# A change to a kernel

A Trainium2 kernel in raw Bass. Each change is traced through the code before it is run; then its result is given, and at the end why.

## The inputs

The reference program's inputs, by name, type and shape:

~~~text
x: float32 [1250, 1024]
src: int32 [20000]
dst: int32 [20000]
L0_gnn_W: float32 [1024, 1024]
L0_gnn_b: float32 [1024]
L0_mix_Wq: float32 [1024, 1024]
L0_mix_bq: float32 [1024]
L0_mix_Wk: float32 [1024, 1024]
L0_mix_bk: float32 [1024]
L0_mix_Wv: float32 [1024, 1024]
L0_mix_bv: float32 [1024]
L0_mix_Wo: float32 [1024, 1024]
L0_mix_bo: float32 [1024]
L0_mix_P: float32 [16, 64, 64]
L0_ffn_Wg: float32 [8, 1024, 128]
L0_ffn_Wu: float32 [8, 1024, 128]
L0_ffn_Wd: float32 [8, 128, 1024]
L0_ffn_Wr: float32 [1024, 8]
L0_ffn_temperature: float32 [1]
~~~

## The kernel

This version passes the check below. Parts that the changes do not touch are left out, as marked.

~~~python
from contextlib import ExitStack
import concourse.bass as bass
import numpy as np
from concourse import mybir
F32 = mybir.dt.float32
F32R = mybir.dt.float32r
F16 = mybir.dt.float16
I32 = mybir.dt.int32
ALU = mybir.AluOpType
ACT = mybir.ActivationFunctionType
AX_X = mybir.AxisListType.X
RMAX = bass.bass_isa.ReduceOp.max
P = 128
N = 1250
D = 1024
NT = (N + P - 1) // P
NP = NT * P
NL = NT // 2
KC = D // P
W = D // 2
# ... lines 21 to 29 stand in the diff
PIECE = 1024
NPIECE = 2 * KC * W // PIECE
# ... lines 32 to 36 left out
KB = 1024
BASE = 16512
OFF_A = BASE
OFF_B = OFF_A + 80 * KB
OFF_E = OFF_A + 64 * KB
OFF_AF = OFF_B + 64 * KB
OFF_AH = OFF_AF + 8 * KB
OFF_AL = OFF_AH + 8 * KB
# ... lines 45 to 50 left out
def gps_layer(nc, x, src, dst, wk_nat, wq_nat, pbd, bk_col, bq_col, wv_pan, bv, wh_pan, bh, wo_t, bo,
              wgu_pan, wd_pan, wr_t, temp, out):
    ctx = ExitStack()
    with ctx:
        def at(name, shape, dt, off):
            return nc.alloc_sbuf_tensor_at(name, shape, dt, offset=off)
        def sem(name):
            return ctx.enter_context(nc.semaphore(name))
        def dram(name, shape, dt=F32):
            return nc.dram_tensor(name, shape, dt, kind="Internal").ap()
        xnT_d = dram("xnT_d", [NT, P, D])
# ... lines 62 to 68 left out
        chi_d = dram("chi_d", [NT, P, NP])
        clo_d = dram("clo_d", [NT, P, NP])
# ... lines 71 to 85 left out
        def sm(name, cols, dt=F32, size=4):
# ... lines 87 to 89 left out
        ident = sm("ident", P)
# ... lines 91 to 100 left out
        flag = sm("flag", 1, I32)
        ones = sm("ones", 1)
        assert small[0] <= 229368
        kvT = at("kvT", [P, 4, P], F32, OFF_TB + 2 * KB)
# ... lines 105 to 111 stand in the diff
                tensors.append(at(name, shape, dt, start))
# ... lines 113 to 132 stand in the diff
        route_s = at("route_s", [P, 2, NT], F32, OFF_TB + 7 * KB)
        r_s, r_none = (route_s[:, k, :] for k in range(2))
        ps = nc.alloc_psum_tensor("ps", [P, 8 * BANK], F32)
        def bank(b, n=BANK):
            return ps[:, b * BANK:b * BANK + n]
        in_x = [sem(f"in_x{k}") for k in range(4)]
        in_fold = sem("in_fold")
# ... lines 140 to 145 stand in the diff
        fb_st = [sem(f"fb_st{p}") for p in range(2)]
# ... lines 147 to 151 left out
        tp_out = sem("tp_out")
# ... lines 153 to 168 stand in the diff
        act_in = [sem(f"act_in{p}") for p in range(2)]
# ... lines 170 to 177 left out
        out_ready = sem("out_ready")
# ... lines 179 to 212 left out
        FIRST = {"kv0": NPIECE // 2, "kv1": NPIECE // 2}
# ... lines 214 to 222 left out
        def before(name, names=JOBS):
# ... lines 224 to 228 left out
        FOLD_BANK = (0, 3)
# ... lines 230 to 246 stand in the diff
                front(t + 1, 1 - p, i + p)
# ... lines 248 to 251 left out
            back(NT - 2, 0, NL - 1)
# ... lines 253 to 259 stand in the diff
                sp.dma_start(actF[:, p, :], source[t]).then_inc(act_in[p], 16)
            def load_bias(parts, v_before):
# ... lines 262 to 264 left out
                for k, part in enumerate(parts):
                    sp.dma_start(bias[:, k * n:(k + 1) * n], part.to_broadcast([P, n])).then_inc(bias_in, 16)
# ... lines 267 to 278 left out
            for t in range(NT):
# ... lines 280 to 282 left out
                if t == NT - 2:
                    sp.wait_ge(edge_step, EDGE_STEPS)
                    for p in range(2):
                        sp.wait_ge(tr_st[p], 16 * 2)
                        sp.dma_start(actF[:, p, :], xnT_d[p]).then_inc(act_in[p], 16)
                sp.wait_ge(tp_out, 2 * t + 4)
                sp.dma_start(xnT_d[t], outT[:, t % 2, :]).then_inc(tr_st[t % 2], 16)
            for p in range(2):
                sp.wait_ge(tr_st[p], 16 * (1 + NL))
# ... lines 292 to 316 stand in the diff
                            sp.wait_ge(out_ready, 2 * (vm + g - 1))
                        elif hf:
                            sp.wait_ge(out_ready, 2 * (V["m0"] + 4))
# ... lines 320 to 425 left out
            for p in range(2):
# ... lines 427 to 446 stand in the diff
                def load(k, p):
                    source = first if k < half else second
                    at = k % half * PIECE
                    pool.dma_start(stage[:, p, :], source[:, at:at + PIECE]).then_inc(stg_in[p], 16)
                if n0 + k0:
                    pool.wait_ge(pan_lo, n0 + k0)
                for k in range(k0, k0 + 2):
                    load(k, k % 2)
                for k in range(k0, NPIECE):
                    p = k % 2
                    at = slice(k * PIECE, (k + 1) * PIECE)
                    pool.wait_ge(pan_hi, n0 + k + 1)
                    pool.tensor_tensor(lo[:, at], stage[:, p, :], hi[:, at].bitcast(F32),
                                       ALU.subtract).then_inc(pan_lo, 1)
# ... lines 461 to 466 stand in the diff
                for k in range(NPIECE):
                    at = slice(k * PIECE, (k + 1) * PIECE)
                    pool.wait_ge(pan_hi, n0 + k + 1)
                    pool.tensor_tensor(lo[:, at], staged(name, k), hi[:, at].bitcast(F32),
                                       ALU.subtract).then_inc(pan_lo, 1)
            qf = qfold_d.rearrange("h q k n -> h q (k n)")
            for n in range(2 * KC):
                pool.wait_ge(fold_out, n + 1)
# ... lines 475 to 484 stand in the diff
            pool.wait_ge(out_ready, 2 * V["m0"])
# ... lines 486 to 488 left out
            pool.wait_ge(out_ready, 2 * V["m1"])
# ... lines 490 to 496 left out
        def _(act):
# ... lines 498 to 512 left out
            def fold_evac(n):
# ... lines 514 to 523 left out
                if k < 4:
# ... lines 525 to 528 left out
                    row = fold[0:1, k % 2, :]
                    act.activation(row, source[0:1, :], ACT.Copy).then_inc(fold_out, 1)
                    act.wait_ge(fold_out, n + 1)
# ... lines 532 to 539 stand in the diff
                    act.wait_ge(fold_out, n + 1)
                    act.dma_start(qfold_d[m // KC, :, m % KC, :], qfold[:, m % 4, :]).then_inc(fold_st[m % 4], 16)
            def split(u, p, k):
                act.wait_ge(act_in[p], 16 * k + 16)
                act.wait_ge(act_used, u + 1)
                act.activation(actH[:, p, :], actF[:, p, :], ACT.Copy).then_inc(act_hi, 1)
# ... lines 546 to 569 left out
            for k in range(4):
# ... lines 571 to 582 stand in the diff
                    act.wait_ge(kb_ready, t + hf * NT + 1)
# ... lines 584 to 593 stand in the diff
                    split_next(name, 1, 1, 0)
                    features(1, 1)
# ... lines 596 to 700 left out
            for t, p, i in tiles(act, 0, NL - 1):
                split_next("d", t, p, i)
            split_next("d", NT - 2, 0, NL - 1)
# ... lines 704 to 710 stand in the diff
                dve.wait_ge(act_in[p], 16 * k + 16)
                dve.wait_ge(act_hi, u + 1)
                dve.tensor_tensor(actL[:, p, :], actF[:, p, :], actH[:, p, :].bitcast(F32), ALU.subtract)\
                   .then_inc(act_lo, 1)
# ... lines 715 to 741 left out
            def edge(ins):
                ins.then_inc(edge_step, 1)
                es[0] += 1
                dve.wait_ge(edge_step, es[0])
# ... lines 746 to 764 left out
            def ln1(t):
                if t + 1 < NT:
                    ln1_stats(t + 1)
                ln1_normalise(t)
            ln1_stats(0)
            for t in range(4):
# ... lines 771 to 828 stand in the diff
# ... lines 829 to 831 left out
                def kv_tile(t, p, i, split_too=True):
                    if split_too:
                        split_next(name, t, p, i)
                    dve.wait_ge(kv_used, t + hf * NT + 1)
                    dve.wait_ge(out_ready, 2 * t + 2 * V[name] + 1)
                    dve.tensor_tensor(tokA[:, p, 0:W], bank(2 * p), bias[:, 0:W], ALU.add).then_inc(kb_ready, 1)
                    dve.wait_ge(out_ready, 2 * t + 2 * V[name] + 2)
# ... lines 839 to 853 stand in the diff
                    kv_tile(1, 1, 0)
                    for t, p, i in tiles(dve, 1, NL):
                        kv_tile(t, p, i)
                dve.wait_ge(kv_used, (hf + 1) * NT + 2)
                for k in range(2):
                    own = slice(k * HD, (k + 1) * HD)
# ... lines 860 to 866 stand in the diff
                    dve.tensor_reduce(degi[:, 0:1], bank(CNT, NT), AX_X, ALU.max).then_inc(dg_max, 1)
                    dve.wait_ge(dg_sqrt, 1)
                    dve.reciprocal(dtmp[:, 2, :], dtmp[:, 1, :]).then_inc(dg, 1)
# ... lines 870 to 1027 left out
            def d_tile(t, p, i):
                dve.wait_ge(x1b_in[p], 16 * i + 16)
                for h in range(2):
                    dve.wait_ge(out_ready, 2 * t + 2 * V["d"] + h + 1)
                    cols = slice(h * W, (h + 1) * W)
                    last = dve.tensor_tensor(tokA[:, p, cols], bank(2 * p + h), tokA[:, p, cols], ALU.add)
                last.then_inc(out_free, 1)
# ... lines 1035 to 1038 left out
            d_tile(NT - 2, 0, NL - 1)
# ... lines 1040 to 1057 stand in the diff
                last.then_inc(tp_ready, 1)
            def fold(n):
                target = bank(FOLD_BANK[n % 2])
# ... lines 1061 to 1066 left out
                for g in range(4):
# ... lines 1068 to 1073 left out
                    mm = pe.matmul(target[0:1 if biases else P, g * P:(g + 1) * P], left, right, start=True,
                                   stop=True)
                mm.then_inc(fold_mm, 1)
# ... lines 1077 to 1115 stand in the diff
                pe.wait_ge(act_lo, u + 1)
                pe.wait_ge(out_free, v + 1)
                for h in range(2):
                    target = bank(2 * p + h)
                    for kc in range(KC):
                        ah = actH[:, p, kc * P:(kc + 1) * P]
                        al = actL[:, p, kc * P:(kc + 1) * P]
                        pe.matmul(target, ah, hi[:, h, kc, :], start=(kc == 0), stop=False)
                        mm = pe.matmul(target, ah, lo[:, h, kc, :], start=False, stop=False)
# ... lines 1125 to 1135 stand in the diff
                    piece = before(name) + (h * KC + kc) // 2
                    if kc % 2 == 0 and (h or name not in FIRST):
                        pe.wait_ge(pan_lo, piece + 1)
                        pe.wait_ge(pan_hi, piece + 1)
                    for p in range(2):
# ... lines 1141 to 1144 left out
                        target = bank(2 * p + h)
# ... lines 1146 to 1148 left out
                        mm = pe.matmul(target, ah, lo[:, h, kc, :], start=False, stop=False)
                        if h == 1 and kc == KC - 1:
                            mm.then_inc(act_used, 1)
# ... lines 1152 to 1157 stand in the diff
                    pe.wait_ge(k_ready, t + hf * NT + 1)
                    pe.wait_ge(out_free, t + V[name] + 3)
                    for g in range(4):
                        mm = pe.matmul(bank(4)[:, g * P:(g + 1) * P], tokA[:, p, W + g * P:W + (g + 1) * P],
# ... lines 1162 to 1188 stand in the diff
                    v, p = V[f"m{hf}"] + g, g % 2
                    pe.wait_ge(wo_in[p], 16 * (2 * hf + g // 2 + 1))
                    pe.wait_ge(out_free, v + 1)
                    for h in range(2):
# ... lines 1193 to 1202 stand in the diff
                    pe.wait_ge(q_relu, 4 + 2 * t + h + 1)
# ... lines 1204 to 1314 left out
~~~

## The check

Each version is built for the chip and then run in the instruction-level simulator with its race detector on. The run must end, and the outputs must be finite and agree with the reference within bounds. A version can fail by a data race, a semaphore race, a deadlock, NaN or inf, wrong values, a read of memory that it has not written, or a refusal by the build. The simulator fills memory that was never written with NaN and refuses most reads of bytes that still belong to an earlier tile.

## Change 1, to the kernel above

~~~diff
--- before.py
+++ after.py
@@ -21,9 +21,16 @@
 BANK = 512
 HD = 64
 E_EDGES = 20000
-GROUP = 4
-NGRP = (E_EDGES + GROUP * P - 1) // (GROUP * P)
-NCH = GROUP * NGRP
+NCH = (E_EDGES + 4 * P - 1) // (4 * P) * 4
+WIN = 32
+NWIN = NP // WIN
+SRCG = NP // 4
+NCHX = NCH + WIN
+RING = 26
+SHIFT = SRCG - WIN
+SHARE = [25, 11, 8, 7, 6, 6, 5, 5, 5, 5] + [4] * 7 + [3] * 22 + [1]
+ORDER = list(range(NWIN - 1, -1, -1))
+SEEN = [sum(SHARE[w] for w in ORDER[:s]) for s in range(NWIN + 1)]
 NEXP = 8
 XH = NEXP // 2
 EPS = 1e-5
@@ -105,7 +112,7 @@
         w_s = [at(f"w_s{k}", [P, 4, D], F32, (OFF_A, OFF_B)[k // 2] + (16 + 32 * (k % 2)) * KB) for k in range(4)]
         xin = at("xin", [P, 4, D], F32, OFF_AL)
         pbd_s = at("pbd_s", [P, KC, P], F32, OFF_BIAS)
-        size = {F32: 4, I32: 4, F16: 2}
+        size = {F32: 4, F32R: 4, I32: 4, F16: 2}
         def lay_out(items, start, stop):
             tensors = []
             for name, shape, dt in items:
@@ -113,20 +120,27 @@
                 start += (int(np.prod(shape[1:])) * size[dt] + 31) // 32 * 32
             assert start <= stop
             return tensors
-        srcI, dstI, ge, inT, ones16, pres, up, down, prod, rngF = lay_out((
-            ("srcI", [P, NCH], I32), ("dstI", [P, NCH], I32), ("ge", [P, NT + 1, NCH], F16),
-            ("inT", [P, NT, NCH], F16), ("ones16", [P, 2], F16), ("pres", [1, NT, NGRP], F16),
-            ("up", [1, NT, NGRP], F16), ("down", [1, NT, NGRP], F16), ("prod", [1, NT, NGRP], F16),
-            ("rngF", [1, NT, 2], F32)), OFF_AF, OFF_AL)
+        srcI, dstI, d5I, d31I, d5F, d31F, srcF, srcG, dmin, cmin, cmax, cin, cx, row4 = lay_out((
+            ("srcI", [P, NCH], I32), ("dstI", [P, NCH], I32), ("d5I", [P, NCH], I32), ("d31I", [P, NCH], I32),
+            ("d5F", [P, NCH], F32), ("d31F", [P, NCH], F32), ("srcF", [P, NCH], F32), ("srcG", [P, NCH], F32),
+            ("dmin", [P, NCH], F32), ("cmin", [P, 2], F32), ("cmax", [P, 2], F32), ("cin", [P, 2, NWIN], F32),
+            ("cx", [P, 2, 2, NWIN], F32), ("row4", [1, 3, NWIN], F32)), OFF_AF, OFF_AH)
         qfold = at("qfold", [P, 4, W], F32, OFF_AH)
-        dstHot, iota, srcF, dstF, id16, zero16, acc, rowid, rng, bkq, dtmp, fold, lnw = lay_out((
-            ("dstHot", [P, GROUP, P], F16), ("iota", [P, NP], F16),
-            ("srcF", [P, NCH], F32), ("dstF", [P, NCH], F32), ("id16", [P, P], F16), ("zero16", [P, P], F16),
-            ("acc", [P, NP], F32), ("rowid", [P, NT], F32), ("rng", [1, NT, 2], I32), ("bkq", [P, 2 * KC], F32),
-            ("dtmp", [P, 4, NT], F32), ("fold", [P, 2, W], F32), ("lnw", [P, 2, 20], F32)), OFF_E, OFF_B)
-        c0 = at("c0", [P, NP], F32R, OFF_B + 16 * KB)
-        c1 = at("c1", [P, NP], F32R, OFF_B + 21 * KB)
-        srcHot = at("srcHot", [P, GROUP, NP], F16, OFF_B + 48 * KB)
+        (iota, iotaW, key1, key2, id16, idq, shifted, qmask, rowid, chunk, first2, share, rng, bkq, dtmp, fold, lnw,
+         rest1, rest2, acc) = lay_out((
+            ("iota", [P, SRCG], F16), ("iotaW", [P, NWIN], F32),
+            ("key1", [P, NCHX], F32), ("key2", [P, NCHX], F32), ("id16", [P, P], F16), ("idq", [P, 4, P], F16),
+            ("shifted", [P, SHIFT + 3 * WIN + SRCG], F16), ("qmask", [P, 4], F32), ("rowid", [P, NT], F32),
+            ("chunk", [P, 2, 2], F32), ("first2", [NWIN, 2], F32), ("share", [1, NWIN], F32),
+            ("rng", [1, 3, NWIN], I32), ("bkq", [P, 2 * KC], F32),
+            ("dtmp", [P, 4, NT], F32), ("fold", [P, 2, W], F32), ("lnw", [P, 2, 20], F32),
+            ("rest1", [P, 2, P], F16), ("rest2", [P, 2, SRCG], F16), ("acc", [P, SRCG], F32)), OFF_E, OFF_B)
+        hot2e, cw0, cw1 = lay_out((("hot2e", [P, RING // 2, SRCG], F16), ("cw0", [P, 3, SRCG], F32R),
+                                   ("cw1", [P, 3, SRCG], F32R)), OFF_B + 16 * KB, OFF_B + 32 * KB)
+        hot2o, hot1 = lay_out((
+            ("hot2o", [P, RING // 2, SRCG], F16), ("hot1", [P, RING, P], F16)),
+            OFF_B + 48 * KB, OFF_B + 64 * KB)
+        hot2 = (hot2e, hot2o)
         late = at("late", [P, 4, PIECE], F32, OFF_E)
         route_t = at("route_t", [P, 9, NT * NEXP], F32, OFF_TB + 4 * KB)
         r_inh, r_dist, r_zone, r_w, r_fb, r_c, r_eq, r_rank, r_mask = (route_t[:, k, :] for k in range(9))
@@ -140,6 +154,7 @@
         in_edges = sem("in_edges")
         in_small = sem("in_small")
         consts = sem("consts")
+        ident_ok = sem("ident_ok")
         fold_mm = sem("fold_mm")
         fold_out = sem("fold_out")
         fold_lo = sem("fold_lo")
@@ -153,16 +168,18 @@
         tr_st = [sem(f"tr_st{p}") for p in range(2)]
         in_w = [sem(f"in_w{k}") for k in range(4)]
         edge_step = sem("edge_step")
-        pres_mm = sem("pres_mm")
+        range_mm = sem("range_mm")
         hot_ready = sem("hot_ready")
         hot_used = sem("hot_used")
+        rest_ready = [sem(f"rest_ready{p}") for p in range(2)]
+        rest_used = [sem(f"rest_used{p}") for p in range(2)]
         cnt_ready = sem("cnt_ready")
-        cnt_free = sem("cnt_free")
+        acc_step = sem("acc_step")
         deg_done = sem("deg_done")
         chi_out = sem("chi_out")
         clo_out = sem("clo_out")
-        chi_st = sem("chi_st")
-        clo_st = sem("clo_st")
+        chi_st = [sem(f"chi_st{k}") for k in range(3)]
+        clo_st = [sem(f"clo_st{k}") for k in range(3)]
         dg = sem("dg")
         dg_sqrt = sem("dg_sqrt")
         dg_max = sem("dg_max")
@@ -230,17 +247,22 @@
         CNT = 5
         NFOLD = 4 * KC + 4
         FOLD_START = (0, 0, 0, 5, 10, 15, 20, 26, 31, 36, 36)
-        PRES_BANK = (1, 2, 4, 5)
-        EDGE_STEPS = 2 + (NT + 1) + 1 + 1 + len(PRES_BANK) + 1 + 4 + 4
+        EDGE_CONV = 7
+        EDGE_IN = 14 + 4 + 8
+        EDGE_PAIR = EDGE_IN + 2
+        EDGE_STEPS = EDGE_PAIR + 4
+        CONSTS = 13 + 5 + len(set(SHARE))
+        def window_bank(s):
+            return bank(5 + s % 3, SRCG)
+        def stored(s, sems):
+            return sems[s % 3], 16 * (s // 3 + 1)
         block = ctx.enter_context(nc.Block())
         def tiles(eng, first=0, last=NL):
             with eng.Fori(first, last) as i:
                 for p in range(2):
                     yield 2 * i + p, p, i
-        def group_range(eng, t):
-            at_t = rng[:].rearrange("a t c -> a (t c)")
-            return (eng.value_load(at_t[0:1, bass.ds(2 * t, 1)], min_val=0, max_val=NGRP - 1),
-                    eng.value_load(at_t[0:1, bass.ds(2 * t + 1, 1)], min_val=1, max_val=NGRP))
+        def range_of(eng, row, w, low, high):
+            return eng.value_load(rng[0:1, row, w:w + 1], min_val=low, max_val=high)
         def staggered(eng, front, back, extra=None):
             front(0, 0, 0)
             for t, p, i in tiles(eng, 0, NL - 1):
@@ -253,7 +275,7 @@
             back(NT - 1, 1, NL - 1)
         @block.sync
         def _(sp):
-            for s in (*tr_st, chi_st, clo_st):
+            for s in tr_st:
                 sp.sem_inc(s, 16)
             def load_act(source, t, u, p):
                 sp.wait_ge(act_lo, u - 1)
@@ -292,25 +314,31 @@
             for p in range(2):
                 sp.wait_ge(fb_st[p], 16 * 2)
             sp.wait_ge(fold_mm, NFOLD)
-            def store_counts(t):
-                sp.wait_ge(chi_out, t + 1)
-                sp.dma_start(chi_d[t], c0[:].bitcast(F32)).then_inc(chi_st, 16)
-                sp.wait_ge(clo_out, t + 1)
-                sp.dma_start(clo_d[t], c1[:].bitcast(F32)).then_inc(clo_st, 16)
+            def store_window(s):
+                t, k = ORDER[s] // 4, ORDER[s] % 4 * WIN
+                for c, done, sems, target in ((cw0, chi_out, chi_st, chi_d), (cw1, clo_out, clo_st, clo_d)):
+                    sp.wait_ge(done, s + 1)
+                    sp.dma_start(target[t][k:k + WIN, :].rearrange("j (g c) -> g j c", g=4),
+                                 c[:, s % 3, :].bitcast(F32)).then_inc(sems[s % 3], 16)
             for hf in range(2):
                 u0, vm = U[f"kv{hf}"], V[f"m{hf}"]
                 load_bias([fbias_d[0:1, hf * W:(hf + 1) * W], bv[:, hf * W:(hf + 1) * W]], V["kv1"] if hf else 0)
                 if hf == 0:
                     for g in range(2):
                         sp.dma_start(woP[:, g, :], wo_t[g]).then_inc(wo_in[g], 16)
-                for t, p, i in tiles(sp, 0, NL - 1):
-                    load_act(xnT_d, t + 2, t + u0 + 2, p)
-                    if hf == 0:
-                        store_counts(t)
-                for t in range(2):
-                    load_act(xnT_d, t, u0 + NT + t, t)
-                    if hf == 0:
-                        store_counts(NT - 2 + t)
+                if hf == 0:
+                    for u in (2, 3):
+                        load_act(xnT_d, u, u, u % 2)
+                    for s in range(NWIN):
+                        u = s // 4 + 3 if s % 4 == 1 else 4
+                        if s == 8 or s % 4 == 1 and 5 <= u <= NT + 1:
+                            load_act(xnT_d, u % NT, u, u % 2)
+                        store_window(s)
+                else:
+                    for t, p, i in tiles(sp, 0, NL - 1):
+                        load_act(xnT_d, t + 2, t + u0 + 2, p)
+                    for t in range(2):
+                        load_act(xnT_d, t, u0 + NT + t, t)
                 for g in range(4 + 1):
                     if 2 * (1 - hf) <= g < 4:
                         if g >= 2:
@@ -427,20 +455,45 @@
                 sp.wait_ge(o_st[p], 16 * NL)
         @block.gpsimd
         def _(pool):
-            for m in (ident, id16, zero16, acc):
-                pool.memset(m[:], 0.0).then_inc(consts, 1)
-            for m in (ones16, ones):
-                pool.memset(m[:], 1.0).then_inc(consts, 1)
-            for m, pattern, base, channel in ((iota, [[1, NP]], 0, 0), (rowid, [[P, NT]], 0, 1),
-                                              (up, [[0, NT], [1, NGRP]], 1, 0),
-                                              (down, [[0, NT], [-1, NGRP]], NGRP, 0)):
-                pool.iota(m[:], pattern, base=base, channel_multiplier=channel,
-                          allow_small_or_imprecise_dtypes=True).then_inc(consts, 1)
-            pool.wait_ge(consts, 10)
+            for m in (ident, id16):
+                pool.memset(m[:], 0.0).then_inc(ident_ok, 1)
+            for m, value in ((idq, 0.0), (shifted, 0.0), (acc, 0.0), (qmask, 1.0), (key1, -1.0), (key2, -1.0),
+                             (cmin, 1000.0), (cmax, -1.0), (ones, 1.0)):
+                pool.memset(m[:], value).then_inc(consts, 1)
+            pool.wait_ge(ident_ok, 2)
             for m in (ident, id16):
                 pool.affine_select(out=m[:], in_=m[:], compare_op=ALU.not_equal, fill=1.0, base=0,
-                                   pattern=[[-1, P]], channel_multiplier=1).then_inc(consts, 1)
-            def load_pair(name, first, second):
+                                   pattern=[[-1, P]], channel_multiplier=1).then_inc(ident_ok, 1)
+            pool.wait_ge(consts, 9)
+            pool.wait_ge(ident_ok, 4)
+            pool.affine_select(out=shifted[:], in_=shifted[:], compare_op=ALU.not_equal, fill=1.0, base=SHIFT,
+                               pattern=[[-1, SHIFT + 3 * WIN + SRCG]], channel_multiplier=1).then_inc(consts, 1)
+            pool.affine_select(out=qmask[:], in_=qmask[:], compare_op=ALU.is_ge, fill=0.0, base=0,
+                               pattern=[[-WIN, 4]], channel_multiplier=1).then_inc(consts, 1)
+            pool.wait_ge(consts, 11)
+            pool.affine_select(out=qmask[:], in_=qmask[:], compare_op=ALU.is_ge, fill=0.0, base=WIN - 1,
+                               pattern=[[WIN, 4]], channel_multiplier=-1).then_inc(consts, 1)
+            pool.wait_ge(consts, 12)
+            pool.tensor_tensor(idq[:], id16[:].unsqueeze(1).to_broadcast([P, 4, P]),
+                               qmask[:].unsqueeze(2).to_broadcast([P, 4, P]), ALU.mult).then_inc(consts, 1)
+            for m, pattern, base, channel in ((iota[:], [[1, SRCG]], 0, 0), (iotaW[:], [[1, NWIN]], 0, 0),
+                                              (rowid[:], [[P, NT]], 0, 1), (chunk[:, :, 0], [[P, 2]], -1000, 1),
+                                              (chunk[:, :, 1], [[P, 2]], 1, 1)):
+                pool.iota(m, pattern, base=base, channel_multiplier=channel,
+                          allow_small_or_imprecise_dtypes=True).then_inc(consts, 1)
+            w = 0
+            for n in sorted(set(SHARE), reverse=True):
+                pool.memset(share[:, w:w + SHARE.count(n)], float(n)).then_inc(consts, 1)
+                w += SHARE.count(n)
+            def add_window(s):
+                if s:
+                    pool.wait_ge(acc_step, 2 * s)
+                pool.wait_ge(chi_out, s + 1)
+                pool.tensor_tensor(acc[:], acc[:], cw0[:, s % 3, :].bitcast(F32), ALU.add).then_inc(acc_step, 1)
+                pool.wait_ge(acc_step, 2 * s + 1)
+                pool.wait_ge(clo_out, s + 1)
+                pool.tensor_tensor(acc[:], acc[:], cw1[:, s % 3, :].bitcast(F32), ALU.add).then_inc(acc_step, 1)
+            def load_pair(name, first, second, after=None):
                 n0, k0 = before(name), FIRST.get(name, 0)
                 half = NPIECE // 2
                 hi, lo = (m[:].rearrange("q a k n -> q (a k n)") for m in PANELS[name])
@@ -461,6 +514,8 @@
                     if k + 2 < NPIECE:
                         pool.wait_ge(pan_lo, n0 + k + 1)
                         load(k + 2, p)
+                    if after:
+                        after(k)
             def split_rest(name):
                 n0 = before(name)
                 hi, lo = (m[:].rearrange("q a k n -> q (a k n)") for m in PANELS[name])
@@ -475,10 +530,17 @@
                 hi, lo = PANELS[f"kv{n // KC}"]
                 pool.tensor_tensor(lo[:, 0, n % KC, :], fold[:, n % 2, :], hi[:, 0, n % KC, :].bitcast(F32),
                                    ALU.subtract).then_inc(fold_lo, 1)
-            load_pair("kv0", None, wv_pan[0])
-            pool.wait_ge(cnt_free, NT + 1)
-            pool.wait_ge(chi_st, 16 * (1 + NT))
-            pool.wait_ge(clo_st, 16 * (1 + NT))
+            def between_pieces(k):
+                if k % 2:
+                    add_window((k - FIRST["kv0"]) // 2)
+            load_pair("kv0", None, wv_pan[0], between_pieces)
+            for s in range(4, NWIN):
+                add_window(s)
+            pool.wait_ge(acc_step, 2 * NWIN)
+            pool.wait_ge(hot_used, SEEN[NWIN])
+            for s in range(NWIN - 3, NWIN):
+                pool.wait_ge(*stored(s, chi_st))
+                pool.wait_ge(*stored(s, clo_st))
             load_pair("kv1", None, wv_pan[1])
             pool.wait_ge(dg_max, 1)
             pool.partition_all_reduce(degi[:, 1:2], degi[:, 0:1], P, RMAX).then_inc(dg_max, 1)
@@ -532,8 +594,6 @@
                     act.dma_start(fbias_d[k // 2:k // 2 + 1, k % 2 * W:(k % 2 + 1) * W], row)\
                        .then_inc(fb_st[k % 2], 16)
                 else:
-                    if m == 0:
-                        act.wait_ge(edge_step, EDGE_STEPS)
                     if m >= 4:
                         act.wait_ge(fold_st[m % 4], 16 * (m // 4))
                     act.activation(qfold[:, m % 4, :], source, ACT.Copy).then_inc(fold_out, 1)
@@ -571,12 +631,18 @@
                 act.wait_ge(fold_st[k], 16 * 4)
             split(0, 0, 0)
             split_next("kv0", 0, 0, 0)
+            def window(s):
+                act.wait_ge(cnt_ready, s + 1)
+                if s >= 3:
+                    act.wait_ge(*stored(s - 3, chi_st))
+                    act.wait_ge(acc_step, 2 * (s - 3) + 1)
+                act.activation(cw0[:, s % 3, :], window_bank(s), ACT.Copy).then_inc(chi_out, 1)
             for k in range(FIRST["kv0"], NPIECE):
                 piece("kv0", k, k % 2)
-            def counts(t):
-                act.wait_ge(cnt_ready, t + 1)
-                act.wait_ge(chi_st, 16 * t + 16)
-                act.activation(c0[:], ps[:, CNT * BANK:CNT * BANK + NP], ACT.Copy).then_inc(chi_out, 1)
+                if k % 2:
+                    window((k - FIRST["kv0"]) // 2)
+            for s in range(4, 8):
+                window(s)
             for hf in range(2):
                 name, nxt = (f"kv{hf}", ("kv1", "q")[hf])
                 def features(t, p):
@@ -584,10 +650,16 @@
                     act.activation(tokB[:, p, 0:W], tokA[:, p, 0:W], ACT.Relu,
                                    scale=vscale[:, bass.ds(t, 1)]).then_inc(k_ready, 1)
                 if hf == 0:
-                    for t, p, i in tiles(act):
-                        features(t, p)
-                        counts(t)
-                        split(t + 2, p, i + 1)
+                    for t in range(NT - 1):
+                        features(t, t % 2)
+                        if t == 0:
+                            split(2, 0, 1)
+                        for s in range(4 * t + 4, 4 * t + 8) if t else ():
+                            window(s)
+                            if s % 4 == 0:
+                                split(t + 2, t % 2, t // 2 + 1)
+                    features(NT - 1, 1)
+                    split(NT + 1, 1, NL)
                 else:
                     features(0, 0)
                     piece(nxt, 0, 0)
@@ -704,7 +776,6 @@
         @block.vector
         def _(dve):
             dve.sem_inc(out_free, 2)
-            dve.sem_inc(cnt_free, 1)
             dve.sem_inc(c_free, 1)
             dve.sem_inc(z_read, 1)
             def split(u, p, k):
@@ -771,58 +842,103 @@
                 ln1(t)
             dve.wait_ge(in_edges, 32)
             edge(dve.tensor_copy(srcF[:], srcI[:]))
-            edge(dve.tensor_copy(dstF[:], dstI[:]))
-            for t in range(NT + 1):
-                edge(dve.tensor_scalar(ge[:, t, :], dstF[:], float(P * t), None, ALU.is_ge))
-            dve.tensor_tensor(inT[:], ge[:, 0:NT, :], ge[:, 1:NT + 1, :], ALU.subtract).then_inc(edge_step, 1)
-            es[0] += 1
-            dve.wait_ge(consts, 12)
+            edge(dve.tensor_scalar(d5I[:], dstI[:], 5, None, ALU.arith_shift_right))
+            edge(dve.tensor_copy(d5F[:], d5I[:]))
+            edge(dve.tensor_scalar(dmin[:], d5F[:], 0.0, 1000.0, ALU.is_lt, ALU.mult))
+            edge(dve.tensor_tensor(dmin[:], dmin[:], d5F[:], ALU.add))
+            edge(dve.tensor_scalar(d31I[:], dstI[:], WIN - 1, None, ALU.bitwise_and))
+            edge(dve.tensor_copy(d31F[:], d31I[:]))
+            assert es[0] == EDGE_CONV
+            dve.wait_ge(consts, CONSTS)
             edge(dve.tensor_scalar(vscale[:], rowid[:], float(N), 1.0 / HD ** 0.5, ALU.is_lt, ALU.mult))
+            edge(dve.tensor_scalar(srcG[:], srcF[:], float(SRCG), None, ALU.is_ge))
+            for g in (2, 3):
+                edge(dve.scalar_tensor_tensor(out=srcG[:], in0=srcF[:], scalar=float(g * SRCG), in1=srcG[:],
+                                              op0=ALU.is_ge, op1=ALU.add))
+            edge(dve.scalar_tensor_tensor(out=key2[:, 0:NCH], in0=srcG[:], scalar=-float(SRCG), in1=srcF[:],
+                                          op0=ALU.mult, op1=ALU.add))
+            edge(dve.scalar_tensor_tensor(out=key1[:, 0:NCH], in0=srcG[:], scalar=float(WIN), in1=d31F[:],
+                                          op0=ALU.mult, op1=ALU.add))
+            edge(dve.scalar_tensor_tensor(out=key1[:, 0:NCH], in0=d5F[:], scalar=512.0, in1=key1[:, 0:NCH],
+                                          op0=ALU.mult, op1=ALU.add))
             ln1(4)
             ln1(5)
-            dve.wait_ge(pres_mm, 4)
-            for k, b in enumerate(PRES_BANK):
-                n = min(3, NT - 3 * k)
-                cols = bank(b)[0:1, 0:n * NCH].rearrange("a (t c k) -> a t c k", t=n, k=GROUP)
-                edge(dve.tensor_reduce(pres[:, 3 * k:3 * k + n, :], cols, AX_X, ALU.max))
-            edge(dve.tensor_scalar(pres[:], pres[:], 1.0, None, ALU.min))
-            for col, weight in ((1, up), (0, down)):
-                edge(dve.tensor_tensor(prod[:], pres[:], weight[:], ALU.mult))
-                edge(dve.tensor_reduce(rngF[:, :, col], prod[:], AX_X, ALU.max))
-            edge(dve.tensor_scalar(rngF[:, :, 0], rngF[:, :, 0], -1.0, float(NGRP), ALU.mult, ALU.add))
-            edge(dve.tensor_scalar(rngF[:, :, 0], rngF[:, :, 0], float(NGRP - 1), None, ALU.min))
-            edge(dve.scalar_tensor_tensor(out=rngF[:, :, 1], in0=rngF[:, :, 0], scalar=1.0, in1=rngF[:, :, 1],
-                                          op0=ALU.add, op1=ALU.max))
-            edge(dve.tensor_copy(rng[:], rngF[:]))
+            dve.wait_ge(range_mm, 1)
+            for c, col, op in ((cmax, 0, ALU.max), (cmin, 2 * P, ALU.min)):
+                edge(dve.tensor_reduce(c[:, 0:1], bank(1)[:, col:col + P], AX_X, op))
+                edge(dve.tensor_reduce(c[0:NCH - P, 1:2], bank(1)[0:NCH - P, col + P:col + 2 * P], AX_X, op))
+            for a in range(2):
+                edge(dve.tensor_scalar(cin[:, a, :], iotaW[:], cmin[:, a:a + 1], None, ALU.is_ge))
+                edge(dve.scalar_tensor_tensor(out=cin[:, a, :], in0=iotaW[:], scalar=cmax[:, a:a + 1],
+                                              in1=cin[:, a, :], op0=ALU.is_le, op1=ALU.mult))
+                for j in range(2):
+                    edge(dve.tensor_scalar(cx[:, a, j, :], cin[:, a, :], chunk[:, a, j:j + 1], None, ALU.mult))
+            assert es[0] == EDGE_IN
+            ln1(6)
+            dve.wait_ge(range_mm, 2)
+            edge(dve.tensor_reduce(first2[:, 0:1], bank(2)[0:NWIN, 0:2 * P], AX_X, ALU.min))
+            edge(dve.tensor_reduce(first2[:, 1:2], bank(2)[0:NWIN, 2 * P:4 * P], AX_X, ALU.max))
+            assert es[0] == EDGE_PAIR
+            ln1(7)
+            dve.wait_ge(range_mm, 3)
+            edge(dve.tensor_scalar(row4[:, 0, :], bank(4)[0:1, 0:NWIN], 1000.0, float(NCH - 1), ALU.add, ALU.min))
+            edge(dve.tensor_tensor(row4[:, 1, :], row4[:, 0, :], share[:], ALU.add))
+            edge(dve.scalar_tensor_tensor(out=row4[:, 2, :], in0=row4[:, 1, :], scalar=1.0,
+                                          in1=bank(4)[0:1, NWIN:2 * NWIN], op0=ALU.add, op1=ALU.max))
+            edge(dve.tensor_copy(rng[:], row4[:]))
             assert es[0] == EDGE_STEPS
-            for t in range(6, NT):
+            for t in range(8, NT):
                 ln1(t)
             dve.wait_ge(xn_ready, NT)
             split(0, 0, 0)
             split(1, 1, 0)
-            seen = dve.alloc_register("groups_seen")
-            dve.reg_mov(seen, 0)
-            def one_hots(t):
-                first, last = group_range(dve, t)
-                with dve.Fori(first, last) as j:
-                    n = dve.snap(seen)
-                    for k in range(GROUP):
-                        dve.wait_ge(hot_used, GROUP * n + k + 1)
-                        dve.tensor_scalar(srcHot[:, k, :], iota[:],
-                                          srcF[:, bass.ds(GROUP * j + k, 1)], None, ALU.is_equal)
-                        dve.tensor_scalar(dstHot[:, k, :], iota[:, bass.ds(P * t, P)],
-                                          dstF[:, bass.ds(GROUP * j + k, 1)], None, ALU.is_equal)\
-                           .then_inc(hot_ready, 1)
-                    dve.reg_add(seen, seen, 1)
-            def counts_rest(t):
-                counts = ps[:, CNT * BANK:CNT * BANK + NP]
-                dve.wait_ge(chi_out, t + 1)
-                dve.wait_ge(clo_st, 16 * t + 16)
-                dve.tensor_tensor(c1[:], counts, c0[:].bitcast(F32), ALU.subtract).then_inc(clo_out, 1)
-                dve.wait_ge(cnt_free, t + 1)
-                dve.tensor_tensor(acc[:], counts, acc[:], ALU.add).then_inc(cnt_free, 1)
+            rests = [dve.alloc_register(f"rests{p}") for p in range(2)]
+            for p in range(2):
+                dve.reg_mov(rests[p], 0)
+            def hot_pair(target1, target2, w, column, ready):
+                dve.tensor_scalar(target1, iota[:, 0:P], key1[:, column], -512.0 * w, ALU.subtract, ALU.is_equal)
+                dve.tensor_scalar(target2, iota[:], key2[:, column], None, ALU.is_equal).then_inc(ready, 1)
+            made = [0]
+            firsts = {}
+            def one_hots(upto):
+                while made[0] < upto:
+                    n = made[0]
+                    s = max(k for k in range(NWIN) if SEEN[k] <= n)
+                    w = ORDER[s]
+                    if n == SEEN[s]:
+                        firsts[s] = range_of(dve, 0, w, 0, NCH - 1)
+                    if n >= RING:
+                        dve.wait_ge(hot_used, n - RING + 1)
+                    hot_pair(hot1[:, n % RING, :], hot2[n % 2][:, n % RING // 2, :], w,
+                             bass.ds(firsts[s] + (n - SEEN[s]), 1), hot_ready)
+                    made[0] += 1
+            def rest(s):
+                w, p = ORDER[s], s % 2
+                start = range_of(dve, 1, w, 1, NCHX - 2)
+                stop = range_of(dve, 2, w, 2, NCHX - 1)
+                with dve.Fori(start, stop) as j:
+                    n = dve.snap(rests[p])
+                    dve.wait_ge(rest_used[p], n + 1)
+                    hot_pair(rest1[:, p, :], rest2[:, p, :], w, bass.ds(j, 1), rest_ready[p])
+                    dve.reg_add(rests[p], rests[p], 1)
+            def window_lo(s):
+                dve.wait_ge(chi_out, s + 1)
+                if s >= 3:
+                    dve.wait_ge(*stored(s - 3, clo_st))
+                    dve.wait_ge(acc_step, 2 * (s - 3) + 2)
+                dve.tensor_tensor(cw1[:, s % 3, :], window_bank(s), cw0[:, s % 3, :].bitcast(F32), ALU.subtract)\
+                   .then_inc(clo_out, 1)
+            def window_step(s):
+                if s:
+                    window_lo(s - 1)
+                if s + 1 < NWIN:
+                    one_hots(SEEN[s + 2])
+                    rest(s + 1)
+                    one_hots(min(SEEN[max(s, 1) - 1] + RING, SEEN[NWIN]))
             dve.memset(kvT[:], 0.0).then_inc(kvT_step, 1)
-            one_hots(0)
+            dve.wait_ge(fold_mm, NFOLD)
+            one_hots(RING)
+            rest(0)
             for hf in range(2):
                 name = f"kv{hf}"
                 dve.wait_ge(bias_in, 32 * (hf + 1))
@@ -839,15 +955,17 @@
                     dve.tensor_tensor(tokA[:, p, W:D], bank(2 * p + 1), bias[:, W:D], ALU.add)\
                        .then_inc(out_free, 1)
                 if hf == 0:
-                    def counting_tile(t, p, i):
-                        kv_tile(t, p, i, split_too=False)
-                        counts_rest(t)
-                        split(t + 2, p, i + 1)
-                    for t, p, i in tiles(dve, 0, NL - 1):
-                        counting_tile(t, p, i)
-                        one_hots(t + 1)
-                    counting_tile(NT - 2, 0, NL - 1)
-                    one_hots(NT - 1)
+                    for s in range(8):
+                        window_step(s)
+                    kv_tile(0, 0, 0, split_too=False)
+                    split(2, 0, 1)
+                    for t in range(1, NT - 1):
+                        kv_tile(t, t % 2, t // 2, split_too=False)
+                        for s in range(4 * t + 4, 4 * t + 8):
+                            window_step(s)
+                            if s % 4 == 0:
+                                split(t + 2, t % 2, t // 2 + 1)
+                    window_lo(NWIN - 1)
                     kv_tile(NT - 1, 1, NL - 1, split_too=False)
                 else:
                     kv_tile(0, 0, 0, split_too=False)
@@ -860,7 +978,6 @@
                     dve.tensor_copy(kvT[own, :, own], bank(4).rearrange("q (g m) -> q g m", g=4)[own, :, own])\
                        .then_inc(kvT_step, 1)
                 if hf == 0:
-                    counts_rest(NT - 1)
                     split(NT + 1, 1, NL)
                     dve.wait_ge(deg_done, 1)
                     dve.tensor_copy(dtmp[:, 0, :], bank(CNT, NT)).then_inc(dg, 1)
@@ -1040,18 +1157,31 @@
             d_tile(NT - 1, 1, NL - 1)
         @block.tensor
         def _(pe):
-            pe.sem_inc(hot_used, GROUP)
+            for p in range(2):
+                pe.sem_inc(rest_used[p], 1)
             pe.sem_inc(act_used, 2)
             pe.sem_inc(kv_used, 2)
             pe.sem_inc(z_ready, 1)
-            pe.wait_ge(consts, 12)
-            def presence():
-                pe.wait_ge(edge_step, 2 + NT + 1 + 1)
-                for k, b in enumerate(PRES_BANK):
-                    n = min(3, NT - 3 * k)
-                    pe.matmul(bank(b)[0:1, 0:n * NCH], ones16[:, 0:1],
-                              inT[:, 3 * k:3 * k + n, :].rearrange("q t c -> q (t c)"), start=True, stop=True)\
-                      .then_inc(pres_mm, 1)
+            pe.wait_ge(ident_ok, 4)
+            def chunk_windows():
+                pe.wait_ge(edge_step, 5)
+                for a, m in enumerate((d5F, dmin)):
+                    pe.transpose(bank(1)[:, 2 * a * P:2 * a * P + P], m[:, 0:P], ident[:])
+                    mm = pe.transpose(bank(1)[0:NCH - P, 2 * a * P + P:2 * a * P + 2 * P], m[:, P:NCH], ident[:])
+                mm.then_inc(range_mm, 1)
+            def window_chunks():
+                pe.wait_ge(edge_step, EDGE_IN)
+                for j in range(2):
+                    for a in range(2):
+                        col = (2 * j + a) * P
+                        mm = pe.transpose(bank(2)[0:NWIN, col:col + P], cx[:, a, j, :], ident[:])
+                mm.then_inc(range_mm, 1)
+            def range_row():
+                pe.wait_ge(edge_step, EDGE_PAIR)
+                for j in range(2):
+                    mm = pe.matmul(bank(4)[0:1, j * NWIN:(j + 1) * NWIN], first2[:, j:j + 1], ident[0:NWIN, 0:NWIN],
+                                   start=True, stop=True)
+                mm.then_inc(range_mm, 1)
             def transposes(source, b):
                 for k in range(4):
                     last = pe.transpose(bank(6 + b)[:, k * P:(k + 1) * P], source[:, k * P:(k + 1) * P], ident[:])
@@ -1077,39 +1207,40 @@
             for t in range(NT):
                 if t == 2:
                     pe.wait_ge(in_fold, 16 * 3)
-                if t == 5:
-                    presence()
+                if t in (4, 6, 8):
+                    (chunk_windows, window_chunks, range_row)[t // 2 - 2]()
                 for n in range(FOLD_START[t], FOLD_START[t + 1]):
                     fold(n)
                 pe.wait_ge(xn_ready, t + 1)
                 for h in range(2):
                     pe.wait_ge(tp_out, 2 * t + h + 1)
                     transposes(tokB[:, t % 2, h * W:(h + 1) * W], h)
-            seen = pe.alloc_register("groups_counted")
-            pe.reg_mov(seen, 0)
-            def count(t):
-                counts = ps[:, CNT * BANK:CNT * BANK + NP]
-                blocks = [(slice(c, min(c + BANK, NP)), counts[:, c:min(c + BANK, NP)])
-                          for c in range(0, NP, BANK)]
-                pe.wait_ge(cnt_free, t + 1)
-                for cols, target in blocks:
-                    pe.matmul(target, zero16[:], iota[:, cols], start=True, stop=False)
-                pe.matmul(counts[:, bass.ds(P * t, P)], id16[:], id16[:], start=False, stop=False)
-                first, last = group_range(pe, t)
-                with pe.Fori(first, last):
-                    n = pe.snap(seen)
-                    for k in range(GROUP):
-                        pe.wait_ge(hot_ready, GROUP * n + k + 1)
-                        for cols, target in blocks:
-                            mm = pe.matmul(target, dstHot[:, k, :],
-                                           srcHot[:, k, cols],
-                                           start=False, stop=False)
-                        mm.then_inc(hot_used, 1)
-                    pe.reg_add(seen, seen, 1)
-                for cols, target in blocks:
-                    mm = pe.matmul(target[:, 0:16], zero16[:], iota[:, 0:16], start=False, stop=True)
-                mm.then_inc(cnt_ready, 1)
-            def gemm(name, t, p):
+            rests = [pe.alloc_register(f"rests_counted{p}") for p in range(2)]
+            for p in range(2):
+                pe.reg_mov(rests[p], 0)
+            def window(s):
+                w, p, target = ORDER[s], s % 2, window_bank(s)
+                if s == 0:
+                    pe.wait_ge(consts, CONSTS)
+                if s >= 3:
+                    pe.wait_ge(chi_out, s - 2)
+                    pe.wait_ge(clo_out, s - 2)
+                for n in range(SEEN[s], SEEN[s + 1]):
+                    pe.wait_ge(hot_ready, n + 1)
+                    pe.matmul(target, hot1[:, n % RING, :], hot2[n % 2][:, n % RING // 2, :],
+                              start=(n == SEEN[s]), stop=False).then_inc(hot_used, 1)
+                start = range_of(pe, 1, w, 1, NCHX - 2)
+                stop = range_of(pe, 2, w, 2, NCHX - 1)
+                with pe.Fori(start, stop):
+                    n = pe.snap(rests[p])
+                    pe.wait_ge(rest_ready[p], n + 1)
+                    pe.matmul(target, rest1[:, p, :], rest2[:, p, :], start=False, stop=False)\
+                      .then_inc(rest_used[p], 1)
+                    pe.reg_add(rests[p], rests[p], 1)
+                g, col = w // 10, SHIFT + w // 10 * WIN - w % 10 * WIN
+                pe.matmul(target, idq[:, g, :], shifted[:, col:col + SRCG], start=False, stop=True)\
+                  .then_inc(cnt_ready, 1)
+            def gemm(name, t, p, between=None):
                 u, v = t + U[name], t + V[name]
                 hi, lo = PANELS[name]
                 pe.wait_ge(act_hi, u + 1)
@@ -1125,11 +1256,14 @@
                         if h == 1 and kc == KC - 1:
                             mm.then_inc(act_used, 1)
                         mm = pe.matmul(target, al, hi[:, h, kc, :], start=False, stop=(kc == KC - 1))
-                    mm.then_inc(out_ready, 1)
+                        if kc == KC - 1:
+                            mm.then_inc(out_ready, 1)
+                        if between and kc % 4 == 3:
+                            between(2 * h + kc // 4)
             def panels(name):
                 pe.wait_ge(pan_lo, before(name) + NPIECE)
                 pe.wait_ge(pan_hi, before(name) + NPIECE)
-            def gemm_first(name, h, first=0, last=KC):
+            def gemm_first(name, h, first=0, last=KC, between=None):
                 u, v = U[name], V[name]
                 hi, lo = PANELS[name]
                 for kc in range(first, last):
@@ -1152,6 +1286,8 @@
                         mm = pe.matmul(target, al, hi[:, h, kc, :], start=False, stop=(kc == KC - 1))
                         if kc == KC - 1 and (h, p) != (0, 1):
                             mm.then_inc(out_ready, 1 + (h == 1 and p == 1))
+                    if between and kc % 2:
+                        between(4 * h + kc // 2)
             for hf in range(2):
                 name = f"kv{hf}"
                 def kv(t, p, first=False, last=False):
@@ -1162,27 +1298,25 @@
                                        tokB[:, p, g * P:(g + 1) * P], start=first and g == 0,
                                        stop=last and g == 3)
                     mm.then_inc(kv_used, 1)
-                def counted(t):
-                    if hf == 0:
-                        count(t)
                 if hf == 0:
                     pe.wait_ge(fold_out, KC)
                     pe.wait_ge(fold_lo, KC)
-                    gemm_first(name, 0)
-                    gemm_first(name, 1)
                     pe.wait_ge(edge_step, EDGE_STEPS)
+                    gemm_first(name, 0, between=window)
+                    gemm_first(name, 1, between=window)
+                    kv(0, 0, first=True)
+                    for t in range(1, NT - 1):
+                        gemm(name, t + 1, (t + 1) % 2, lambda q: window(4 * t + 4 + q))
+                        kv(t, t % 2)
                 else:
                     gemm_first(name, 0)
                     gemm_first(name, 1)
-                counted(0)
-                kv(0, 0, first=True)
-                with pe.Fori(0, NL - 1) as i:
-                    for p in (1, 0):
-                        t = 2 * i + 2 - p
-                        counted(t)
-                        gemm(name, t + 1, 1 - p)
-                        kv(t, p)
-                counted(NT - 1)
+                    kv(0, 0, first=True)
+                    with pe.Fori(0, NL - 1) as i:
+                        for p in (1, 0):
+                            t = 2 * i + 2 - p
+                            gemm(name, t + 1, 1 - p)
+                            kv(t, p)
                 kv(NT - 1, 1, last=True)
                 pe.wait_ge(kvT_step, 1 + 2 * (hf + 1))
                 for g in range(4):
@@ -1193,10 +1327,16 @@
                         pe.matmul(bank(2 * p + h), kvT[:, g, :], woP[:, p, h * W:(h + 1) * W], start=True,
                                   stop=True).then_inc(out_ready, 1)
                 if hf == 0:
-                    pe.wait_ge(cnt_free, NT + 1)
+                    pe.wait_ge(acc_step, 2 * NWIN)
                     for c in range(NT):
-                        mm = pe.matmul(bank(CNT)[:, c:c + 1], acc[:, c * P:(c + 1) * P], ones[:], start=True,
-                                       stop=True)
+                        g, col = c * P // SRCG, c * P % SRCG
+                        if col + P <= SRCG:
+                            mm = pe.matmul(bank(CNT)[:, c:c + 1], acc[:, col:col + P], qmask[:, g:g + 1], start=True,
+                                           stop=True)
+                        else:
+                            for r, cols, q in ((0, slice(col, SRCG), g), (HD, slice(0, HD), g + 1)):
+                                mm = pe.matmul(bank(CNT)[r:r + HD, c:c + 1], acc[:, cols], qmask[:, q:q + 1],
+                                               start=True, stop=True)
                     mm.then_inc(deg_done, 1)
             def q_transposes(t, p, i):
                 for h in range(2):
~~~

### Trace

1. The diff, hunk by hunk.
- Constants: `GROUP`/`NGRP` go and `NCH` is redefined without them; `WIN`, `NWIN`, `SRCG`, `NCHX`, `RING`, `SHIFT`, `SHARE`, `ORDER`, `SEEN` come.
- Layout: edge buffers at `OFF_AF`; keys, `acc` and `rest1/2` at `OFF_E`; `hot1`, `hot2e/o`, `cw0/1` inside the `OFF_B` panels.
- Semaphores: `ident_ok`, `range_mm`, `rest_ready/used`, `acc_step`, three each of `chi_st`/`clo_st`.
- Helpers: `window_bank` (banks 5 to 7), `stored`, `range_of`.
- SP: `store_window`, and a new order of `load_act`.
- Pool: new constants, `add_window`, `between_pieces`, new waits before kv1.
- ACT: the edge wait in the fold goes; `window(s)`, with features unrolled.
- DVE: new edge steps, `one_hots`, `rest`, `window_lo`, `window_step`.
- PE: three range stages, `window(s)` as `between` in the gemms, a new degree sum.

2. Numbers. `N=1250` gives `NT=10`, `NP=1280`. `NCH=160`, `NWIN=40`, `SRCG=320`, `NCHX=192`, `SHIFT=288`. `SHARE` has 10+7+22+1=40 entries and sums to 178. In `ORDER` the shares run 1, then 22 threes, so `SEEN` starts 0,1,4,7,10,13. `NPIECE = 2 * KC * W // PIECE` is 2·8·512/1024 = 8, so `FIRST["kv0"]` is 4.

3. Space. `OFF_AF`: nine 640-byte arrays are 5760; `cmin`/`cmax` 64, `cin` 320, `cx` 640, `row4` 480: 7264 of 8192. `OFF_E`: 640+160+768+768+256+1024+1408+32+64+32+32+160+480+64+160+4096+160+512+1280+1280 = 13376 of 16384. The `OFF_B` blocks are 8320+3840+3840=16000 and 8320+6656=14976, each under 16384. All asserts hold.

4. Does removing ACT's wait on `EDGE_STEPS` let `qfold` overwrite edge data? The edge layout now ends at `OFF_AH`, where `qfold` begins. That closes it. Do the hot buffers overwrite the fold weights `w_s`? `dve.wait_ge(fold_mm, NFOLD)` precedes `one_hots(RING)`, which closes it.

5. Constant counts. Pool does 9 memsets, two selects (11), a third (12), `idq` (13), 5 iotas (18), then one memset per distinct share. The distinct shares are 25,11,8,7,6,5,4,3,1, nine, so 27 = `CONSTS`. Edge steps: 7 conversions, then `vscale`, three for `srcG`, `key2`, two for `key1` = 14; four reductions and eight more = 26 = `EDGE_IN`; 28; 32. These agree.

6. Can the range stages hang? PE at t=4 needs edge step 5, the second write of `dmin`. PE at t=6 needs 26, which DVE reaches after `ln1(5)` and `range_mm` 1. PE at t=8 needs 28, reached before `ln1(7)`. SP waits for step 32 at t=8 ahead of its own store, but `range_row` comes at the start of PE's t=8. No cycle there.

7. Index ranges. A fixed share reads columns up to 159+24=183, below 192; rests start at 184 at most. In `hot_pair` the test is iota − key1 = −512w, and the padding value −1 gives iota+1, never ≤ 0. Each window bank holds 320 fp32, under 512. `start=(n == SEEN[s])` clears the bank's bits as the Trainium skill's PSUM page describes, and all columns are written by that matmul.

8. The rest loop always runs at least once: row 2 is `row4[1] + 1.0` maxed with the last chunk, so stop ≥ start+1. PE's `window(s)` therefore always waits for at least one `rest_ready[p]` belonging to window s.

9. Who evacuates each window? PE runs `gemm_first(name, 0, between=window)` with `between(4 * h + kc // 2)` at odd kc: windows 0,1,2,3 in h=0 and 4 to 7 in h=1. ACT runs
`for k in range(FIRST["kv0"], NPIECE): piece(...)` with `if k % 2: window((k - FIRST["kv0"]) // 2)`.
The range is 4,5,6,7. k=5 gives window 0, k=7 gives window 1. Then `for s in range(4, 8): window(s)`. Are windows 2 and 3 taken by another line? The later loop starts at `4 * t + 4` with t≥1, so at 8. No printed ACT line calls `window(2)` or `window(3)`.

10. Is the piece count really 8? The term `(h * KC + kc) // 2` in PE's own index ends at 15//2 = 7, and `load` uses `k % half * PIECE` with half=4, covering 4096 = KC·W columns. Both confirm 8. Pool has the same gap: `between_pieces` yields windows 0 and 1, and then `for s in range(4, NWIN)`.

11. Following the machine. DVE makes 26 hots and `rest(0)`. Step 0 pushes `rest(1)`; step 1 does `window_lo(0)` and `rest(2)`; step 2 does `window_lo(1)` and `rest(3)`. ACT's windows 0 and 1 supply `chi_out` 1 and 2. PE completes windows 0 to 3: window 3 needs `chi_out` and `clo_out` at 1 only. `cnt_ready` reaches 4.

12. Step 3 begins with `window_lo(2)`: `dve.wait_ge(chi_out, 3)`. ACT's next increment of `chi_out` is in `window(4)`, behind `act.wait_ge(cnt_ready, 5)`. The fifth `cnt_ready` comes from PE's `window(4)`, which after its three hots waits on `rest_ready[0]` for window 4's rest. That is pushed by `rest(4)`, which stands in DVE's step 3 after `window_lo(2)`. DVE waits for ACT, ACT for PE, PE for DVE.

13. Could PE pass without the rest? Windows 0 and 2 consumed all earlier even-slot rests, each loop having the same bounds on both engines, and step 8 shows at least one more is needed. So the cycle holds on every schedule. Independently, Pool's `add_window(4)` waits `acc_step` 8 when only windows 0 and 1 have brought it to 4, and SP's third `store_window` stalls as well.

14. Another place: in step 7, `rest(8)` with two or more chunks would wait on PE's window 8, which lies behind `kv(0, 0)` and `kv_tile(0)`. That depends on the edge data and comes later.

15. Remaining risk ahead of the cycle: the store with `"j (g c) -> g j c"` gives DRAM a [4,32,320] shape against [128,320] in SBUF; the printed lines do not show whether the builder accepts it. Until the stall, banks 5 to 7 and the `cw` slots 0 and 1 have a wait for each reuse. The forecast is a hang: the cycle of step 12 is certain and the first fault met, ahead of the possible one in step 14.

Verdict before the run: it deadlocks (chance of passing: 3 in 100).

### Result

The version deadlocked.

~~~text
DeadlockException: Deadlock detected!
simulate(): machine quiescent with 8 timeline(s) still parked — deadlock:
  Core 0: ACT waits for PE, PE waits for DVE, DVE waits for ACT.
  The program has branches, so an instruction said to be still to come may never run.
  Core 0: ACT is stuck at I-1640 (EventSemaphore, just before kernel.py:639): cnt_ready (Sem137) is 4 and must be >= 5. PE I-8517 (Matmult, kernel.py:1241) would add 1, but comes 3 instructions after I-8513, where PE is stuck; 35 more instructions would add to it.
  Core 0: PE is stuck at I-8513 (Matmult, kernel.py:1237): rest_ready0 (Sem133) is 2 and must be >= 3. DVE I-3401 (TensorScalarPtr, kernel.py:900) would add 1, but comes 13 instructions after I-3367, where DVE is stuck; 17 more instructions would add to it.
  Core 0: DVE is stuck at I-3367 (TensorTensor, kernel.py:929): chi_out (Sem140) is 2 and must be >= 3. ACT I-1641 (Activation, kernel.py:639) would add 1, but comes 1 instruction after I-1640, where ACT is stuck; 35 more instructions would add to it.
  Core 0: PL is stuck at I-962 (EventSemaphore, just before kernel.py:492): acc_step (Sem138) is 4 and must be >= 8. PL I-963 (TensorTensor, kernel.py:492) would add 1, but comes 1 instruction after this wait, on the same engine; 71 more instructions would add to it.
  Core 0: SP is stuck at I-199 (DMACopy, kernel.py:321): chi_out (Sem140) is 2 and must be >= 3. ACT I-1641 (Activation, kernel.py:639) would add 1, but comes 1 instruction after I-1640, where ACT is stuck; 35 m
~~~

## Trying a fix

Steps 9 and 12 found it: `chi_out` is 2 and must be >= 3, since ACT's `if k % 2` yields windows 0 and 1 only. Pool's `acc_step`, 4 against 8, is the same slip in `between_pieces`. Four pieces must supply four windows on both engines.

~~~diff
--- before.py
+++ after.py
@@ -532,6 +532,5 @@
                                    ALU.subtract).then_inc(fold_lo, 1)
             def between_pieces(k):
-                if k % 2:
-                    add_window((k - FIRST["kv0"]) // 2)
+                add_window(k - FIRST["kv0"])
             load_pair("kv0", None, wv_pan[0], between_pieces)
             for s in range(4, NWIN):
@@ -640,6 +639,5 @@
             for k in range(FIRST["kv0"], NPIECE):
                 piece("kv0", k, k % 2)
-                if k % 2:
-                    window((k - FIRST["kv0"]) // 2)
+                window(k - FIRST["kv0"])
             for s in range(4, 8):
                 window(s)
~~~

Pieces 4 to 7 now carry windows 0 to 3 on ACT and Pool, so both reach 40. Loads 6 and 7 are issued before the additions that could hold them, and PE's windows 4 to 7 find their pieces. The remaining risk is step 14: a second chunk in `rest(8)` would hang, depending on the edges. Left-out lines and values past the stall are also untested, yet a pass is the likelier outcome. Chance of passing: 77 in 100.

The patched version passed the check.

The run confirms that the ring is gone; the patched version was not run on a chip. The patch cures the fault and gives up nothing of the change; neither hunk was run alone. "Loads 6 and 7 are issued before the additions that could hold them" fails for load 7, which follows `add_window(0)`; that is harmless, as neither ACT's `window(0)` nor DVE's `window_lo(0)`, for which that addition waits, needs piece 7.

## Why change 1 failed

The deciding rule comes from the code: a `wait_ge` whose value is not yet reached and whose only further increments lie behind that same wait, directly or through other engines, never passes. Before the change, each engine that counted went through the same `NT` tiles, so no engine's list of tiles fell short. A chip would hang too (not run): the Trainium skill's page on debugging hangs names unsatisfiable semaphore waits as a cause.

The trace in hindsight. The forecast before the change's run was right. Step 9 decided it, by listing k = 4 to 7 against `range(4, 8)`; steps 11 and 12 traced the ring, and step 13 gave Pool's stall. Step 8's "the last chunk" is that chunk's number plus one, as `chunk[:, :, 1]` has base 1; its conclusion holds. Step 15's sentence that banks 5 to 7 "have a wait for each reuse" was not shown for the takeover of banks 6 and 7 from the earlier transposes, where evacuation lines are left out. Its doubt about the rearranged store is settled: the program was built, and the patched version passed with that store. The possible stall of step 14, `rest(8)` with two or more chunks, also stands in the patched version; the check's run did not meet it.

To carry over. When per-window work is interleaved into loops on several engines, list the window numbers each engine handles, loop by loop, and compare the lists: here the lists of PE and DVE run 0, 1, 2, 3, 4, while those of ACT and Pool run 0, 1, 4.
